# A change to a kernel

A Trainium2 kernel in raw Bass. Each change is traced through the code before it is run; then its result is given, and at the end why.

## The inputs

From the reference program:

~~~python
kernel_name = 'mk_gnn_ffn_d4_gnn_r32_4fab12'
~~~

The reference program's inputs, by name, type and shape:

~~~text
x: float32 [3125, 256]
src: int32 [50000]
dst: int32 [50000]
edge_weight: float32 [50000]
L0_gnn_W: float32 [4, 256, 64]
L0_gnn_att: float32 [4, 128]
L0_ffn_gate_w: float32 [256, 8]
L0_ffn_gate_b: float32 [8]
L0_ffn_W1: float32 [8, 256, 512]
L0_ffn_b1: float32 [8, 512]
L0_ffn_W2: float32 [8, 512, 256]
L0_ffn_b2: float32 [8, 256]
L1_gnn_W_u: float32 [8, 256]
L1_gnn_b_u: float32 [8]
L1_gnn_W_v: float32 [8, 256]
L1_ffn_attention_mask: float32 [8, 1, 1, 128]
L1_ffn_wr: float32 [256, 1]
L1_ffn_br: float32 [1]
L1_ffn_w1: float32 [256, 1024]
L1_ffn_b1: float32 [1024]
L1_ffn_w2: float32 [1024, 256]
L1_ffn_b2: float32 [256]
L2_gnn_fc_w: float32 [3, 256, 256]
L2_gnn_fc_b: float32 [3, 256]
L2_gnn_ch_w: float32 [3, 4, 64, 64]
L2_gnn_ch_b: float32 [3, 4, 64]
L2_gnn_mlp_w: float32 [256, 768]
L2_gnn_mlp_b: float32 [256]
L2_ffn_W_gat: float32 [256, 16]
L2_ffn_att_src: float32 [4, 4]
L2_ffn_att_dst: float32 [4, 4]
L2_ffn_b_gat: float32 [16]
L2_ffn_ln_gamma: float32 [16]
L2_ffn_ln_beta: float32 [16]
L2_ffn_W1: float32 [4, 256, 512]
L2_ffn_b1: float32 [4, 512]
L2_ffn_W2: float32 [4, 512, 256]
L2_ffn_b2: float32 [4, 256]
L2_ffn_edge_index: int32 [2, 32768]
L3_gnn_W1l: float32 [256, 512]
L3_gnn_W1r: float32 [256, 512]
L3_gnn_a1: float32 [4, 128]
L3_gnn_b1: float32 [512]
L3_gnn_W2l: float32 [512, 256]
L3_gnn_W2r: float32 [512, 256]
L3_gnn_a2: float32 [1, 256]
L3_gnn_b2: float32 [256]
L3_ffn_Wg: float32 [8, 256]
L3_ffn_bg: float32 [8]
L3_ffn_W1: float32 [8, 1024, 256]
L3_ffn_b1: float32 [8, 1024]
L3_ffn_W2: float32 [8, 256, 1024]
L3_ffn_b2: float32 [8, 256]
~~~

## The kernel

This version passes the check below. Parts that the changes do not touch are left out, as marked.

~~~python
from contextlib import ExitStack, contextmanager
import numpy as np
import concourse.bass as bass
from concourse import mybir
F32 = mybir.dt.float32
BF16 = mybir.dt.bfloat16
F32R = mybir.dt.float32r
I32 = mybir.dt.int32
ALU = mybir.AluOpType
ACT = mybir.ActivationFunctionType
AX = mybir.AxisListType
P = 128
# ... lines 13 to 115 left out
def sort_edges(nc, C, g, dst_rows, dst_cols, src_cols, w_cols):
# ... lines 117 to 119 left out
    with ExitStack() as outer:
# ... lines 121 to 132 left out
        with phase(nc) as ph:
# ... lines 134 to 146 left out
            with nc.Block() as block:
# ... lines 148 to 207 left out
                def _(act):
# ... lines 209 to 211 left out
                    with act.Fori(0, TURNS) as i:
                        for s in range(2):
                            hold(act, counted[s], i + 2, act_passed)
                            act.activation(counts[:, bass.ds(i * (2 * SUB) + s * SUB, SUB), :],
                                           psum[:, s, 0, 0:SUB * NT].rearrange("p (j l) -> p j l", j=SUB),
                                           ACT.Copy).then_inc(taken[s], 1)
# ... lines 218 to 458 left out
class Pass:
    def __init__(self, graph, source, target, feats, cols, heads, slope, score, inner, mask, dead=None,
# ... lines 461 to 463 left out
        self.target = target
        self.feats = feats
        self.cols = cols
        self.heads = heads
        self.slope = slope
        self.score = score
        self.inner = inner
        self.mask = mask
        self.target_ends = target_ends
        self.dead = dead
    def per_head(self, ap):
        if self.inner == "h":
            return ap.rearrange("p a (f h) -> p a f h", h=self.heads)
        return ap.rearrange("p a (h f) -> p a h f", h=self.heads)
    def spread(self, ap):
        each = self.feats // self.heads
        return wide(ap, 2, each) if self.inner == "h" else wide(ap, 3, each)
def weight_rows(nc, C, e, run_rows, last_state):
    g, F, K, R = e.graph, e.feats, SLOTS, e.graph.R
    RING, WR, SR = 12, 4, 6
    with phase(nc) as ph:
        G = ph.sb("G", [P, RING, K, F])
        weighed = ph.sb("weighed", [P, WR, K, F])
        state = ph.sb("state", [P, SR, F])
        psum = ph.ps("psum", [P, WR, 512])
        gathered, stored = ph.sem_ring("gathered", RING), ph.sem_ring("stored", SR)
        weighed_made, summed, state_made = ph.sem("weighed_made"), ph.sem("summed"), ph.sem("state_made")
        with nc.Block() as block:
            @block.gpsimd
            def _(pool):
                for r in range(R):
                    if r >= RING:
                        pool.wait_ge(weighed_made, r - RING + 1)
                    for k in range(K):
                        pool.indirect_dma_start(
                            out=G[:, r % RING, k, :], out_offset=None, in_=e.source,
                            in_offset=bass.IndirectOffsetOnAxis(ap=g.src[:, r * K + k:r * K + k + 1], axis=0)
                        ).then_inc(gathered[r % RING], 16)
            @block.scalar
            def _(act):
                for r in range(R):
                    act.wait_ge(gathered[r % RING], 16 * K * (r // RING + 1))
                    if r >= WR:
                        act.wait_ge(summed, r - WR + 1)
                    for k in range(K):
                        last = act.activation(weighed[:, r % WR, k, :], G[:, r % RING, k, :], ACT.Copy,
                                              scale=g.weight[:, r, k:k + 1])
                    last.then_inc(weighed_made, 1)
            @block.tensor
            def _(pe):
                for r in range(R):
                    pe.wait_ge(weighed_made, r + 1)
                    if r >= WR:
                        pe.wait_ge(state_made, r - WR + 1)
                    for k in range(K):
                        last = pe.matmul(psum[:, r % WR, 0:F], C.ident[:], weighed[:, r % WR, k, :],
                                         start=(k == 0), stop=(k == K - 1))
                    last.then_inc(summed, 1)
            @block.vector
            def _(v):
                for r in range(R):
                    v.wait_ge(summed, r + 1)
                    if r >= SR:
                        v.wait_ge(stored[r % SR], 16 * (r // SR))
                    if r == 0:
                        v.tensor_copy(state[:, 0, :], psum[:, 0, 0:F]).then_inc(state_made, 1)
                    else:
                        v.scalar_tensor_tensor(state[:, r % SR, :], state[:, (r - 1) % SR, :], g.cont[:, r:r + 1],
                                               psum[:, r % WR, 0:F], ALU.mult, ALU.add).then_inc(state_made, 1)
                    v.drain()
                v.tensor_copy(last_state[:], state[:, (R - 1) % SR, :])
            @block.sync
            def _(sp):
                for r in range(R):
                    sp.wait_ge(state_made, r + 1)
                    sp.dma_start(run_rows[:, r, :], state[:, r % SR, :]).then_inc(stored[r % SR], 16)
                for s in range(SR):
                    sp.wait_ge(stored[s], 16 * ((R - s + SR - 1) // SR))
def sum_rows(nc, C, e, run_rows, last_state, top):
    g, F, H, K, R = e.graph, e.feats, e.heads, SLOTS, e.graph.R
# ... lines 544 to 549 stand in the diff
        state = ph.sb("state", [P, SR, W])
        at_end = ph.sb("at_end", [P, R, H])
        target = ph.sb("target", [P, R, H])
        last_target = ph.sb("last_target", [P, H])
        score_e = ph.sb("score_e", [P, CH, K, H])
        score_x = ph.sb("score_x", [P, 2, CH, K + 1, H])
        dead = ph.sb("dead", [P, CH, K, H])
        best = ph.sb("best", [P, CH, H])
        lowered = ph.sb("lowered", [P, R, K])
        psum = ph.ps("psum", [P, PB, 512])
        power_banks = ph.ps("power", [P, 3, 512])
        power = power_banks[:, :, 0:CH * (K + 1) * H].rearrange("p b (s k h) -> p b s k h", s=CH, k=K + 1)
        ends_in, last_in = ph.sem("ends_in"), ph.sem("last_in")
        gathered, stored = ph.sem_ring("gathered", RING), ph.sem_ring("stored", SR)
        scored, powered, weighed_made, summed, state_made = (ph.sem(n) for n in (
            "scored", "powered", "weighed_made", "summed", "state_made"))
        with nc.Block() as block:
            @block.gpsimd
            def _(pool):
                pool.indirect_dma_start(
                    out=last_target[:], out_offset=None, in_=e.target,
                    in_offset=bass.IndirectOffsetOnAxis(ap=g.last_node[:, 0:1], axis=0)).then_inc(last_in, 16)
                for r in range(R):
                    if r >= RING:
                        pool.wait_ge(weighed_made, r - RING + 1)
                    for k in range(K):
                        pool.indirect_dma_start(
                            out=G[:, r % RING, k, :], out_offset=None, in_=e.source,
                            in_offset=bass.IndirectOffsetOnAxis(ap=g.src[:, r * K + k:r * K + k + 1], axis=0)
                        ).then_inc(gathered[r % RING], 16)
            @block.scalar
            def _(act):
                for c, (s, n) in enumerate(chunks):
                    act.wait_ge(scored, c + 1)
                    if c * CH >= WR:
                        act.wait_ge(summed, s + n - WR)
                    at = s % WR
# ... lines 587 to 592 stand in the diff
                    pe.wait_ge(weighed_made, r + 1)
                    if r >= PB:
                        pe.wait_ge(state_made, r - PB + 1)
                    for k in range(K):
                        last = pe.matmul(psum[:, r % PB, 0:W], C.ident[:], weighed[:, r % WR, k, :],
                                         start=(k == 0), stop=(k == K - 1))
                    last.then_inc(summed, 1)
            @block.vector
            def _(v):
                v.tensor_scalar(lowered[:], e.mask[:], 1.0, MASKED, ALU.subtract, ALU.mult)
                v.memset(top[:, 0, :], -MASKED / 10)
                v.wait_ge(ends_in, 16)
                v.wait_ge(last_in, 16)
                v.tensor_copy(at_end[:, R - 1, :], last_target[:])
                v.drain()
                for h in range(H):
                    v.tensor_tensor_scan(target[:, R - 1::-1, h], g.cont[:, R:0:-1], at_end[:, R - 1::-1, h],
                                         0.0, ALU.mult, ALU.add)
                v.drain()
                def score(c, s, n):
                    q, now = c % 2, score_e[:, 0:n]
                    v.drain()
                    for r in range(s, s + n):
                        v.wait_ge(gathered[r % RING], 16 * K * (r // RING + 1))
                    v.tensor_tensor(now, G[:, s % RING:s % RING + n, :, F:W], wide(target[:, s:s + n, :], 2, K), ALU.add)
                    v.drain()
                    v.scalar_tensor_tensor(now, now, e.slope, now, ALU.mult, ALU.max)
                    v.drain()
                    if e.dead is not None:
                        v.tensor_scalar(dead[:, 0:n], now, 0.0, e.dead, ALU.is_equal, ALU.mult)
                        v.drain()
                        v.tensor_tensor(now, now, dead[:, 0:n], ALU.add)
                        v.drain()
                    v.tensor_tensor(now, now, wide(lowered[:, s:s + n, :], 3, H), ALU.add)
                    v.drain()
                    v.tensor_reduce(best[:, 0:n], now.rearrange("p s k h -> p s h k"), AX.X, ALU.max)
                    v.drain()
                    for r in range(s, s + n):
                        v.scalar_tensor_tensor(top[:, r + 1, :], top[:, r, :], g.apart[:, r:r + 1], best[:, r - s],
                                               ALU.add, ALU.max)
                        v.drain()
                    if c >= 2:
                        v.wait_ge(powered, c - 1)
                    for r in range(s, s + n):
                        v.scalar_tensor_tensor(score_x[:, q, r - s, K], top[:, r, :], g.apart[:, r:r + 1],
                                               top[:, r + 1, :], ALU.add, ALU.subtract)
                    v.tensor_tensor(score_x[:, q, 0:n, 0:K], now, wide(top[:, s + 1:s + n + 1, :], 2, K),
                                    ALU.subtract).then_inc(scored, 1)
                def weigh(c, s, n):
                    v.wait_ge(powered, c + 1)
                    for r in range(s, s + n):
                        v.tensor_tensor(e.per_head(weighed[:, r % WR, :, 0:F]), e.per_head(G[:, r % RING, :, 0:F]),
                                        e.spread(power[:, c % 3, r - s, 0:K]), ALU.mult).then_inc(weighed_made, 1)
                def carry_on(c, s, n):
                    for r in range(s, s + n):
                        to, of = state[:, r % SR], state[:, (r - 1) % SR]
                        if r >= SR:
                            v.wait_ge(stored[r % SR], 16 * (r // SR))
                        if r:
                            v.tensor_tensor(e.per_head(to[:, 0:F].unsqueeze(1)), e.per_head(of[:, 0:F].unsqueeze(1)),
                                            e.spread(power[:, c % 3, r - s, K:K + 1]), ALU.mult)
                            v.tensor_tensor(to[:, F:W], of[:, F:W], power[:, c % 3, r - s, K], ALU.mult)
                            v.drain()
                            v.wait_ge(summed, r + 1)
                            v.tensor_tensor(to, to, psum[:, r % PB, 0:W], ALU.add).then_inc(state_made, 1)
                        else:
                            v.wait_ge(summed, 1)
                            v.tensor_copy(to, psum[:, 0, 0:W]).then_inc(state_made, 1)
                        v.drain()
# ... lines 662 to 668 stand in the diff
                v.tensor_copy(last_state[:], state[:, (R - 1) % SR, :])
            @block.sync
            def _(sp):
                sp.dma_start(at_end[:], e.target_ends.rearrange("(p r) h -> p r h", p=P)).then_inc(ends_in, 16)
                for r in range(R):
                    sp.wait_ge(state_made, r + 1)
                    sp.dma_start(run_rows[:, r, :], state[:, r % SR, :]).then_inc(stored[r % SR], 16)
                for s in range(SR):
                    sp.wait_ge(stored[s], 16 * ((R - s + SR - 1) // SR))
def att_rows(nc, C, e, att, run_rows, last_state, top):
    g, F, H, K = e.graph, e.feats, e.heads, SLOTS
    R, W = g.R, F + H
    RING = 6
    TURNS, REST = divmod(R, RING)
    with phase(nc) as ph:
        stage = ph.sb("stage", [P, RING, K * 4], I32)
        G = ph.sb("G", [P, RING, K + 1, W])
        T = ph.sb("T", [P, RING, W])
        weighed = ph.sb("weighed", [P, K + 1, F])
        score_e = ph.sb("score_e", [P, RING, K + 1, H])
        score_x = ph.sb("score_x", [P, RING, K + 1, H])
        best = ph.sb("best", [P, 1, H])
        prob = ph.sb("prob", [P, RING, K + 2, H])
        lowered = ph.sb("lowered", [P, R, K])
        idx_in, gathered, consumed = (ph.sem_ring(n, RING) for n in ("idx_in", "gathered", "consumed"))
        scored, powered = ph.sem_ring("scored", RING), ph.sem_ring("powered", RING)
        state_ready, state_out, state_free = (ph.sem_ring(n, RING) for n in (
            "state_ready", "state_out", "state_free"))
        flipped, bent, attended, seen = (ph.sem_ring(n, 2) for n in ("flipped", "bent", "attended", "seen"))
        sp_passed, pool_passed, v_passed, act_passed, pe_passed = (ph.sem(n) for n in (
            "sp_passed", "pool_passed", "v_passed", "act_passed", "pe_passed"))
        bent_sb = ph.sb("bent_sb", [P, 2, DC, K, P])
        ident_k = ph.sb("ident_k", [P, K, P])
        have_ident = ph.sem("have_ident")
        psum_t = ph.ps("psum_t", [P, 2, DC, K, P])
        psum_e = ph.ps("psum_e", [P, 2, 512])
        idx_view = g.records.rearrange("(p r k) c -> p r (k c)", p=P, k=K)
        per_turn = 16 * (K + 1)
        with nc.Block() as block:
            @block.sync
            def _(sp):
                for s in range(RING):
                    sp.dma_start(stage[:, s, :], idx_view[:, s, :]).then_inc(idx_in[s], 16)
                def store_state(i, s):
                    to = (s + 1) % RING
                    hold(sp, state_ready[to], i + 1, sp_passed)
                    sp.dma_start(run_rows[:, bass.ds(i * RING + s, 1), :].rearrange("p o f -> p (o f)"),
                                 G[:, to, K, :]).then_inc(state_out[to], 16)
                def state_stored(i, s):
                    to = (s + 1) % RING
                    hold(sp, state_out[to], i * 16 + 16, state_free[to])
                def next_indices(i, s):
                    hold(sp, gathered[s], i * per_turn + per_turn, sp_passed)
                    sp.dma_start(stage[:, s, :], idx_view[:, bass.ds(i * RING + (RING + s), 1), :]
                                 .rearrange("p o c -> p (o c)")).then_inc(idx_in[s], 16)
                with sp.Fori(0, TURNS - 1) as i:
                    for s in range(RING):
                        next_indices(i, s)
                        store_state(i, s)
                        if s:
                            state_stored(i, s - 1)
                    state_stored(i, RING - 1)
                for s in range(RING):
                    if s < REST:
                        next_indices(TURNS - 1, s)
                    store_state(TURNS - 1, s)
                    if s:
                        state_stored(TURNS - 1, s - 1)
                state_stored(TURNS - 1, RING - 1)
                for s in range(REST):
                    store_state(TURNS, s)
                    state_stored(TURNS, s)
            @block.gpsimd
            def _(pool):
                def gather(i, s):
                    hold(pool, idx_in[s], i * 16 + 16, pool_passed)
                    hold(pool, consumed[s], i + 1, pool_passed)
                    for k in range(K):
                        pool.indirect_dma_start(
                            out=G[:, s, k, :], out_offset=None, in_=e.source,
# ... lines 749 to 760 left out
            def _(pe):
                pe.wait_ge(have_ident, 1)
                def flip(i, s):
# ... lines 764 to 766 left out
                    for b in range(DC):
                        pe.matmul(psum_t[:, q, b].rearrange("p k n -> p (k n)"), T[:, s, b * P:(b + 1) * P],
                                  ident_k[:].rearrange("p k n -> p (k n)"), start=True, stop=False)
                        for k in range(K):
                            last = pe.matmul(psum_t[:, q, b, k, :], G[:, s, k, b * P:(b + 1) * P], C.ident[:],
# ... lines 772 to 797 left out
            def _(act):
# ... lines 799 to 804 left out
                def power(i, s, n):
                    hold(act, scored[s], i + 1, act_passed)
                    act.activation(prob[:, s:s + n, 1:K + 2], score_x[:, s:s + n], ACT.Exp).then_inc(powered[s], 1)
# ... lines 808 to 818 left out
            def _(v):
# ... lines 820 to 822 left out
                v.memset(G[:, 0, K, :], 0.0)
# ... lines 824 to 830 left out
                def score(i, s, n):
# ... lines 832 to 837 left out
                    v.tensor_tensor(now, G[:, s:s + n, 0:K, F:W], wide(to, 2, K), ALU.add)
# ... lines 839 to 859 left out
                def weigh(i, s):
                    r, to = bass.ds(i * RING + s, 1), (s + 1) % RING
                    hold(v, powered[s], i + 1, v_passed)
                    v.tensor_tensor(prob[:, s, 0], prob[:, s, K + 1], G[:, s, K, F:W], ALU.mult)
                    v.tensor_tensor(e.per_head(weighed[:]), e.per_head(G[:, s, :, 0:F]),
# ... lines 865 to 867 left out
                    v.tensor_reduce(G[:, to, K, F:W], prob[:, s, 0:K + 1].rearrange("p k h -> p h k"), AX.X,
                                    ALU.add)
                    v.tensor_reduce(G[:, to, K, 0:F], weighed[:].rearrange("p k f -> p f k"), AX.X,
# ... lines 871 to 882 left out
                v.tensor_copy(last_state[:], G[:, R % RING, K, :])
def edge_pass(nc, C, e, att, finish):
    g, F, H, K = e.graph, e.feats, e.heads, SLOTS
    R = g.R
    soft = e.score != "weight"
    W = F + (H if soft else 0)
# ... lines 889 to 892 left out
    with ExitStack() as outer:
# ... lines 894 to 904 left out
        with phase(nc) as ph:
# ... lines 906 to 921 left out
            spread, topped, spread2, shifted, powered, carried = (ph.sem(n) for n in (
                "spread", "topped", "spread2", "shifted", "powered", "carried"))
            last_top = top[:, R, :]
            with nc.Block() as block:
# ... lines 926 to 932 left out
                def _(pe):
                    if soft:
# ... lines 935 to 943 left out
                        pe.wait_ge(powered, 1)
                        for h in range(H):
                            if e.inner == "h":
# ... lines 947 to 964 left out
                def _(act):
                    if soft:
                        act.wait_ge(shifted, 1)
                        act.activation(masked[:], masked[:], ACT.Exp, scale=-1.0)
                        act.activation(factor[:], factor[:], ACT.Exp).then_inc(powered, 1)
                @block.vector
                def _(v):
# ... lines 972 to 975 left out
                    if soft:
# ... lines 977 to 993 left out
                        v.wait_ge(powered, 1)
# ... lines 995 to 1000 left out
                    for i in range(NG):
# ... lines 1002 to 1005 left out
                        mine = got[:, i * GRP:(i + 1) * GRP, :]
                        v.wait_ge(added, i + 1)
                        v.wait_ge(landed[i], 16 * GRP)
                        if soft:
                            v.tensor_scalar(den[:], psum_n[:, :, W:WC], 1.0, None, ALU.add)
                            v.drain()
                            v.tensor_tensor(e.per_head(mine[:, :, 0:F]), e.per_head(mine[:, :, 0:F]), e.spread(den[:]),
                                            ALU.mult)
                            v.tensor_tensor(mine[:, :, F:W], mine[:, :, F:W], den[:], ALU.mult)
                            v.drain()
                        v.tensor_tensor(mine, mine, psum_n[:, :, 0:W], ALU.add).then_inc(read, 1)
                        v.drain()
                        if soft:
                            v.tensor_scalar(den2[:], mine[:, :, F:W], 0.0, None, ALU.is_le)
                            v.drain()
                            v.tensor_tensor(den[:], mine[:, :, F:W], den2[:], ALU.add)
# ... lines 1022 to 1024 left out
                            v.tensor_tensor(e.per_head(mine[:, :, 0:F]), e.per_head(mine[:, :, 0:F]), e.spread(den2[:]),
                                            ALU.mult)
                            v.drain()
                        finish.vector(v, slice(i * GRP, (i + 1) * GRP), mine)
# ... lines 1029 to 1050 left out
class ToTable:
    def __init__(self, table, cols, bias=None, scale=None, raw=False):
        self.table, self.cols, self.bias, self.scale, self.raw = table, cols, bias, scale, raw
    def vector(self, v, tiles, got):
        out = got[:, :, 0:self.cols]
        if self.scale is not None:
            v.tensor_tensor(out, out, wide(self.scale[:, tiles], 2, self.cols), ALU.mult)
# ... lines 1058 to 1063 left out
def turn(nc, C, xT, table=None, cols=D, norm=True, keep_table=None, add=False, parts=None):
    KB = cols // P
    with phase(nc) as ph:
# ... lines 1067 to 1077 left out
        with nc.Block() as block:
# ... lines 1079 to 1132 left out
            def _(act):
# ... lines 1134 to 1136 left out
                with act.Fori(0, NG) as i:
                    for s in range(GRP):
                        hold(act, turned, i * GRP + (s + 1), act_passed)
                        for to in (xT,) if parts is None else (parts[0], xT):
                            last = act.activation(to[:, :, bass.ds(i * UNIT + s * P, P)],
                                                  psum[:, s, 0:cols].rearrange("p (b q) -> p b q", q=P), ACT.Copy)
                        last.then_inc(taken, 1)
def project(nc, C, xT, jobs, cols, K=D, extra=0, at_ends=None):
    KB, J = K // P, len(jobs)
    with phase(nc) as ph:
# ... lines 1147 to 1162 left out
        def spot(i, j):
            return slice((j % 2) * GRP, (j % 2 + 1) * GRP) if J > 1 else bass.ds(i * GRP, GRP)
        def one(i, j, s):
            return slice((j % 2) * GRP + s, (j % 2) * GRP + s + 1) if J > 1 else bass.ds(i * GRP + s, 1)
        with nc.Block() as block:
# ... lines 1168 to 1212 left out
            def _(act):
                with act.Fori(0, NG) as i:
                    for s in range(GRP):
                        hold(act, made, i * (J * GRP) + ((J - 1) * GRP + s + 1), act_passed)
                        act.activation(x[:, s], xT[:, :, bass.ds(i * UNIT + s * P, P)], ACT.Copy).then_inc(staged, 1)
# ... lines 1218 to 1255 left out
    before = scratch
# ... lines 1257 to 1267 left out
def choose_experts(nc, C, logits, gates, E, K, among_chosen):
    with phase(nc) as ph:
# ... lines 1270 to 1274 left out
        shifted, powered = ph.sem("shifted"), ph.sem("powered")
        with nc.Block() as block:
            @block.scalar
            def _(act):
                act.wait_ge(shifted, 1)
                act.activation(prob[:], prob[:], ACT.Exp).then_inc(powered, 1)
            @block.vector
            def _(v):
# ... lines 1283 to 1287 left out
                v.wait_ge(powered, 1)
# ... lines 1289 to 1325 left out
def experts(nc, C, parts, gates, E, H, func, w1, b1, w2, b2):
    HC = H // P
    with phase(nc) as ph:
# ... lines 1329 to 1353 left out
        with nc.Block() as block:
# ... lines 1355 to 1383 left out
            def _(pe):
# ... lines 1385 to 1391 left out
                def expert(e):
                    hold(pe, w1_split, e + 2, pe_passed)
                    with pe.Fori(0, NG) as c:
                        u = e * NG + c
                        for m in range(HC):
                            s = m % 2
                            hold(pe, h_taken[s], u * H2 + (m // 2 + 1), pe_passed)
                            for half in range(2):
                                nodes = bass.ds(c * UNIT + half * HALF, HALF)
                                for k in range(DC):
                                    block_of = slice(m * P, (m + 1) * P)
# ... lines 1403 to 1410 left out
                        def second(t, m):
                            tile = slice(t * P, (t + 1) * P)
# ... lines 1413 to 1476 left out
def channel_mix(nc, C, xT, fc_w, fc_b, ch_w, scale, table):
    with phase(nc) as ph:
# ... lines 1479 to 1491 left out
        with nc.Block() as block:
# ... lines 1493 to 1533 left out
            def _(v):
# ... lines 1535 to 1537 left out
                with v.Fori(0, NG) as i:
# ... lines 1539 to 1541 left out
                    v.tensor_tensor(rows[:], flat, wide(scale[:, bass.ds(i * GRP, GRP)], 2, D), ALU.mult)
                    v.drain()
                    v.sem_inc(ready, 1)
def add_product(nc, C, xT, weight, bias=None):
    with phase(nc) as ph:
# ... lines 1547 to 1554 left out
        with nc.Block() as block:
# ... lines 1556 to 1573 left out
            def _(act):
                with act.Fori(0, NG) as i:
                    for s in range(GRP):
                        hold(act, made, i * GRP + (s + 1), act_passed)
                        act.activation(x[:, s], xT[:, :, bass.ds(i * UNIT + s * P, P)], ACT.Copy).then_inc(staged, 1)
# ... lines 1579 to 1633 left out
def score_experts(nc, C, table, b_gat, gamma, beta, logits):
    F, E = 16, 4
# ... lines 1636 to 1680 left out
def build(nc, a, out, layers=8):
    class C:
        pass
    with ExitStack() as ctx:
# ... lines 1685 to 1766 left out
        for step in range(3):
# ... lines 1768 to 1772 left out
            with rows((P, D)) as (bias,):
                load_rows(nc, [(bias[:], a["L2_gnn_ch_b"][step:step + 1, :].broadcast_to([P, D]))])
                edge_pass(nc, C, Pass(main, mixed, None, D, D, 1, None, "weight", "f", None), None,
                          ToTable(conv, D, bias=bias, scale=main.norm_in))
# ... lines 1777 to 1912 left out
~~~

## The check

Each version is built for the chip and then run in the instruction-level simulator with its race detector on. The run must end, and the outputs must be finite and agree with the reference within bounds. A version can fail by a data race, a semaphore race, a deadlock, NaN or inf, wrong values, a read of memory that it has not written, or a refusal by the build. The simulator fills memory that was never written with NaN and refuses most reads of bytes that still belong to an earlier tile. The race detector takes semaphore waits and drains, with what follows from them, as order. Queue order serves between TensorE's matmuls and transposes, except in the row-tile case below; on another engine it does not order a compute instruction's write after an earlier compute instruction's read, whatever the distance. It also counts as data races, when nothing orders them, two engines on one PSUM bank and 32-partition quadrant, reads included; two matmuls from different row tiles of one tiling mode into one bank and quadrant; and two Pool instructions in which different Q7 cores both read or both write the same 16 partitions, the cores being counted from each operand's start partition. A wait on an engine's compute instruction covers its earlier compute instructions. Most reads of SBUF or PSUM bytes last written under another tensor's name are refused, padding included.

## Change 1, to the kernel above

~~~diff
--- before.py
+++ after.py
@@ -544,6 +544,7 @@
     W = F + H
     RING, CH, WR, SR, PB = 12, 3, 9, 6, 5
     chunks = [(s, min(CH, R - s)) for s in range(0, R, CH)]
+    by_head = e.inner == "f"
     with phase(nc) as ph:
         G = ph.sb("G", [P, RING, K, W])
         weighed = ph.sb("weighed", [P, WR, K, W])
@@ -587,6 +588,15 @@
                     act.activation(power[:, c % 3, 0:n], score_x[:, c % 2, 0:n], ACT.Exp)
                     act.activation(weighed[:, at:at + n, :, F:W], score_x[:, c % 2, 0:n, 0:K, :],
                                    ACT.Exp).then_inc(powered, 1)
+                    if by_head:
+                        act.drain()
+                        for r in range(s, s + n):
+                            for k in range(K):
+                                for h in range(H):
+                                    mine = slice(h * (F // H), (h + 1) * (F // H))
+                                    last = act.activation(weighed[:, r % WR, k, mine], G[:, r % RING, k, mine], ACT.Copy,
+                                                          scale=weighed[:, r % WR, k, F + h:F + h + 1])
+                            last.then_inc(weighed_made, 1)
             @block.tensor
             def _(pe):
                 for r in range(R):
@@ -662,7 +672,7 @@
                 for c in range(len(chunks) + 2):
                     if c < len(chunks):
                         score(c, *chunks[c])
-                    if 0 <= c - 1 < len(chunks):
+                    if 0 <= c - 1 < len(chunks) and not by_head:
                         weigh(c - 1, *chunks[c - 1])
                     if c >= 2:
                         carry_on(c - 2, *chunks[c - 2])
~~~

### Trace

1. Hunks in order.
   - Hunk 1 adds the Python flag `by_head = e.inner == "f"` in `sum_rows`. No buffer is touched.
   - Hunk 2, on ScalarE, adds a drain after the two Exps. It then adds per-row, per-slot, per-head Copies from `G` into `weighed[..., 0:F]`, scaled by `weighed[..., F+h]`, with `weighed_made` raised once a row.
   - Hunk 3, on VectorE, skips `weigh(c - 1, ...)` when `by_head` holds. That removes its `weighed_made` increments and its `v.wait_ge(powered, c + 1)`.

2. Is the slicing right? For inner "f", `per_head` uses `(h f)`, so head h owns columns h·F/H to (h+1)·F/H. `mine` is that range. The scale is a [P,1] fp32 SBUF operand, and ACTIVATE computes func(scale·in + bias) with per-partition scales (the Trainium skill, "ScalarE: Activation LUTs"). The operands are legal and the products match the old ones.

3. Is the scale ready when read? The second Exp writes `weighed[:, at:at+n, :, F:W]`, and `act.drain()` follows before any Copy. For chunk 0, at=0 and rows 0..2 use the same slots. For chunk 3, s=9, at=0 and r % 9 = 0..2. These agree.

4. Does ScalarE read gathered `G`? It waits `scored >= c+1`. VectorE raises that only after `v.wait_ge(gathered[r % RING], ...)` for every row of the chunk, so the data has landed. Pool reuses a slot after `weighed_made >= r-11`, which now follows the ScalarE read. The VectorE score read precedes `scored`, so it is covered as well.

5. Is slot reuse of `weighed` ordered? Chunk 3 waits `summed >= 9+3-9 = 3`, so rows 0..2 have been consumed by PE. PE had waited `weighed_made` for them, which also covers the old scale reads. A middle chunk, c=5, waits summed >= 9, which frees rows 6..8. Reuse is ordered.

6. Can the new chain deadlock? ScalarE chunk c needs sums of chunk c-3, and PE row r needs `state_made >= r-4`. VectorE runs `carry_on(c-3)` in iteration c-1, before `score(c)`. `carry_on(c-3)` needs `weighed_made` only for chunk c-3, whose scores were issued earlier. The increments number one a row, as PE expects. No cycle appears.

7. The removed wait: who now orders VectorE's reads of `power` after ScalarE's Exp? `carry_on(c-2)` reads `power[:, (c-2)%3, r-s, K:K+1]` before its `v.wait_ge(summed, r + 1)`.
   - Iteration c=2: `score(2)` waits `powered >= 1`, and `carry_on(0)` reads chunk 0. Ordered.
   - Middle iteration c=7: `score(7)` waits `powered >= 6`, so chunks 0..5 are done, and `carry_on(5)` is ordered.
   - Let L = len(chunks). Iteration L-1: `score(L-1)` waits `powered >= L-2`, which covers chunks up to L-3, and `carry_on(L-3)` is fine.
   - Iteration L: no score runs and weigh is skipped. `carry_on(L-2)` needs `powered >= L-1`, and no such wait remains.

8. Does another wait cover iteration L? The last `summed` wait was for the last row of chunk L-3. It implies ScalarE finished that chunk's Copies, but the Exp of chunk L-2 comes after them. `stored[r % SR]` concerns row r-6. The gathers for chunk L-1 depend on `weighed_made` no later than row R-12. None reaches the Exp of chunk L-2.
   The first row of chunk L-2 therefore reads `power` bank (L-2)%3 unordered with ScalarE's write. Its second tensor_tensor, on `to[:, F:W]`, also precedes the summed wait. After `summed >= s+1` the rest of that chunk is ordered. Iteration L+1 repeats the hole for the first row of chunk L-1.

9. Is the pair also a bank matter? Both engines touch the same PSUM bank and all quadrants. The Trainium skill, "PSUM — Partial Sum Buffer", says such access is not arbitrated and needs semaphore guarding. Timing may well leave the Exp finished first, but the detector judges by order.

10. Does `by_head` hold anywhere in `sum_rows`? The calls with soft scores are left out. The printed Pass with inner "f" has score "weight" and goes elsewhere by its score kind. `edge_pass` branches on `e.inner == "h"` inside its soft code, which suggests both layouts occur there. If no soft pass had "f", the change would be inert. That is the remaining doubt.

11. Weighing: slots, gathers, scale and counts all close. The missing order on `power` in the last two iterations does not, and it holds on every schedule wherever `by_head` is true. The forecast is a data race between ScalarE's Exp and VectorE's `carry_on` on `power`.

Verdict before the run: it fails with a data race (chance of passing: 12 in 100).

### Result

The version failed with a data race.

~~~text
PsumBankConflict: PSUM bank conflict (core 0): DVE READ(power_9) and the earlier Activation WRITE(power_9) both use PSUM bank 5, partitions 0-31, and nothing orders them: the earlier instruction is Activation instruction #2031 and engine DVE is only synchronized with Activation instructions through #2030.
Prior Instruction I-5463 : ACT Activation wait:S[summed_9]>=111 out=[dt.float32@power_9_set:[[1536, 128], [1, 60]]] in=[dt.float32@score_x_9_set+60:[[120, 128], [1, 60]], 0, 1, 0] func=ActivationFunctionType.Exp 
Current Instruction I-8231 : DVE TensorTensor wait:S[stored3_9]>=304 out=[dt.float32@state_9_set+780:[[1560, 128], [1, 256]]] in=[dt.float32@state_9_set+520:[[1560, 128], [1, 256]], dt.float32@power_9_set+16:[[1536, 128], [1, 4], [0, 64]]] op=AluOpType.mult 
~~~

## Trying a fix

Steps 7 and 8 found this. `summed_9>=111` identifies chunk 39, `stored3_9>=304` row 117, its first; Activation #2031 writes `power_9`, while DVE knows only #2030. A repair must order every carry after its chunk's Exp, so the wait belongs in `carry_on`, covering both final iterations.

~~~diff
--- before.py
+++ after.py
@@ -655,4 +655,5 @@
                                         e.spread(power[:, c % 3, r - s, 0:K]), ALU.mult).then_inc(weighed_made, 1)
                 def carry_on(c, s, n):
+                    v.wait_ge(powered, c + 1)
                     for r in range(s, s + n):
                         to, of = state[:, r % SR], state[:, (r - 1) % SR]
~~~

`powered` rises once a chunk on the second Exp, so `c + 1` covers the first Exp, which writes `power`. Where `weigh` still runs, the wait is already met. ScalarE's chunk c needs only sums through chunk c-3, already served by earlier carries, so no cycle arises. The slots of `weighed`, `G` and `score_x` keep their order. A second fault hidden in left-out lines is the small remaining risk. Chance of passing: 94 in 100.

The patched version passed the check.

The pass confirms that the missing `powered` wait was the whole fault the check saw; the patched version was not run on a chip. The wait cures the race and keeps the weighing on ScalarE. Where scoring or `weigh` already waited as far, it orders nothing new. The forecast's "needs only sums through chunk c-3" is too narrow: the Exp also waits `scored, c + 1`, which is raised by then. No other printed place needs mending.

## Why change 1 failed

The deciding rule stands in the check and in the Trainium skill, "PSUM — Partial Sum Buffer": two engines on one bank and quadrant need an order made by semaphores. Before the change, `weigh`, run one iteration ahead of `carry_on` for the same chunk, supplied it. It also ordered the data itself: `carry_on` reads the very values that the Exp writes. A chip does not arbitrate, so an overlap would raise an error and can give wrong data, and a read ahead of the Exp would take the powers that chunk c-3 left in `power[:, c % 3]`.

The trace in hindsight. The forecast was right, and by the real cause. Steps 7 and 8 decided it, and both hold. Step 10's doubt, whether `by_head` holds in a soft pass, rested on left-out calls; the reported conflict settles that it does. Steps 2 to 6, on slices, scale, slots and deadlock, are consistent with the pass of the patched version.

To carry over. When a helper is skipped and its work moves to another engine, list the waits inside it and test each later reader in the pipeline's tail iterations, where the scoring stage's own wait no longer runs.
